# Conditioned transformer layer with biased attention, feed-forward network and expert adapters

A Trainium2 kernel in raw Bass, and a series of changes to it. Each change is traced through the code, then its result is given.

The kernel runs three blocks in turn: `setup_block` prepares conditioning values, `attention_block` treats the eight batches one per trip, and `network_block` treats them in four pairs. In attention, SP loads inputs and bias tiles, the tensor engine fills PSUM banks with scores, VectorE adds the bias and takes the row maximum, ScalarE applies `Exp`, and GpSimd splits the projections into three bf16 pieces and copies the values. The network block streams each pair through normalisation, a feed-forward network, two adapters and a rotation, with one set of buffers for each `u`. Ordering between engines is explicit: instructions raise semaphores, and `Count.at` turns a batch or pair index into the value a consumer waits for. Credited semaphores start ahead, so the first trip finds its buffers free.

## The inputs

The reference program's inputs, by name, type and shape:

~~~text
x: float32 [8, 512, 256]
itok_B_34_63: int32 [8]
fside_Bx16xSxS_0: float32 [8, 16, 512, 512]
itok_B_0_15: int32 [8]
condB_theta: float32 [8]
condB_phi: float32 [8]
mask_Bx1xSxS_bk0: bool [8, 1, 512, 512]
L0_cond_W_ada: float32 [256, 512]
L0_cond_b_ada: float32 [512]
L0_cond_Wq: float32 [256, 256]
L0_cond_bq: float32 [256]
L0_cond_Wk: float32 [256, 256]
L0_cond_bk: float32 [256]
L0_cond_Wv: float32 [256, 256]
L0_cond_bv: float32 [256]
L0_cond_Wo: float32 [256, 256]
L0_cond_bo: float32 [256]
L0_cond_W1: float32 [256, 1024]
L0_cond_b1: float32 [1024]
L0_cond_W2: float32 [1024, 256]
L0_cond_b2: float32 [256]
L0_cond_g2: float32 [256]
L0_cond_beta2: float32 [256]
L1_cond_down_W: float32 [64, 256]
L1_cond_down_b: float32 [64]
L1_cond_up_W: float32 [256, 64]
L1_cond_up_b: float32 [256]
L1_cond_expert_W: float32 [16, 64, 64]
L1_cond_expert_b: float32 [16, 64]
L1_cond_domain_emb: float32 [16, 64]
L1_cond_ln_gamma: float32 [256]
L1_cond_ln_beta: float32 [256]
L3_cond_down_W: float32 [64, 256]
L3_cond_down_b: float32 [64]
L3_cond_up_W: float32 [256, 64]
L3_cond_up_b: float32 [256]
L3_cond_expert_W: float32 [16, 64, 64]
L3_cond_expert_b: float32 [16, 64]
L3_cond_domain_emb: float32 [16, 64]
L3_cond_ln_gamma: float32 [256]
L3_cond_ln_beta: float32 [256]
~~~

## The kernel

This version passes the check below. Parts that the changes do not touch are left out, as marked.

~~~python
from contextlib import ExitStack
import numpy as np
import concourse.bass as bass
from concourse import mybir
F32 = mybir.dt.float32
BF16 = mybir.dt.bfloat16
I32 = mybir.dt.int32
U8 = mybir.dt.uint8
ALU = mybir.AluOpType
ACT = mybir.ActivationFunctionType
P = 128
B, S, D, H, HD, F = 8, 512, 256, 16, 16, 1024
A, E = 64, 16
QT = S // P
DC = D // P
FC = F // P
HC = H // DC
G = 4
NG = H // G
VW = 32
STEPS = H * QT
EPS = 1e-5
MASKED = -1e30
QPIECE = [0, 0, 1, 0, 2, 1, 1, 2]
KPIECE = [0, 1, 0, 2, 0, 1, 2, 1]
NP8 = len(QPIECE)
INPUTS = [
# ... lines 28 to 33 left out
BY_FEATURE = ("b_ada", "bq", "bk", "bo", "b1", "b2", "g2", "beta2")
def apart(eng, sem):
    eng.sem_inc(sem, 1)
class Count:
    def __init__(self, sem, per, ahead):
        self.sem, self.per, self.ahead = sem, per, ahead
    def at(self, b, k):
        return b * self.per + (self.ahead + k)
# ... lines 42 to 53 left out
def setup_block(nc, d, v, k):
    with ExitStack() as ctx:
        def sb(name, shape, dt=F32):
            return ctx.enter_context(nc.sbuf_tensor(name, shape, dt))
        def sem(name):
            return ctx.enter_context(nc.semaphore(name))
# ... lines 60 to 74 left out
        ada_ps = ctx.enter_context(nc.psum_tensor("ada_ps", [P, 4, B], F32))
# ... lines 76 to 106 left out
        def _(sp):
            for dst, src in conds:
                sp.dma_start(dst, src).then_inc(cond_in, 16)
            for dst, src in loads:
                sp.dma_start(dst, src).then_inc(loaded, 16)
            sp.wait_ge(clipped, 1)
            for b in range(B):
                e = sp.value_load(domi[0:1, b:b + 1], min_val=0, max_val=E - 1)
                for l, n in enumerate((1, 3)):
                    for dst, name in ((wsel[:, l, b, :], "expert_W"), (bsel[:, l, b:b + 1], "expert_b"),
                                      (dsel[:, l, b:b + 1], "domain_emb")):
                        src = d[f"L{n}_cond_{name}"]
                        if name == "expert_W":
                            src = src[bass.ds(e, 1)].rearrange("e i o -> (e i) o")
                        else:
                            src = src[bass.ds(e, 1)].rearrange("e a -> a e")
                        sp.dma_start(dst, src).then_inc(chosen, 16)
            sp.wait_ge(loaded, 16 * len(loads))
            sp.wait_ge(chosen, 16 * 6 * B)
        @block.vector
        def _(dve):
            n = [0]
            def link(ins):
                n[0] += 1
                ins.then_inc(dve_step, 1)
                dve.wait_ge(dve_step, n[0])
# ... lines 133 to 152 left out
            link(dve.tensor_scalar(arg[:, 1], tokf[:, 1], freq[:, 0:1], None, ALU.mult))
            link(dve.scalar_tensor_tensor(turns[:], arg[:], 1.0 / (2.0 * np.pi), quarter[:], ALU.mult, ALU.add))
            link(dve.tensor_scalar(turns[:], turns[:], 12582912.0, None, ALU.add))
            link(dve.tensor_scalar(turns[:], turns[:], -12582912.0, None, ALU.add))
            for part in TWO_PI_PARTS:
                link(dve.scalar_tensor_tensor(arg[:], turns[:], -part, arg[:], ALU.mult, ALU.add))
            link(dve.scalar_tensor_tensor(arg[:], quarter[:], 2.0 * np.pi, arg[:], ALU.mult, ALU.add))
            dve.tensor_scalar(arg[:], arg[:], 3.1415925, -3.1415925, ALU.min, ALU.max).then_inc(sines, 1)
            dve.wait_ge(sines, 2)
# ... lines 162 to 178 left out
        def _(act):
            act.wait_ge(sines, 1)
            act.activation(k["trig"][:], arg[:], ACT.Sin).then_inc(sines, 1)
            act.wait_ge(sines, 2)
            act.activation(emb[:], k["trig"][:, 0:2], ACT.Silu).then_inc(embedded, 1)
        @block.tensor
        def _(pe):
            pe.wait_ge(embedded, 1)
            pe.wait_ge(cond_in, 16 * len(conds))
            for c in range(4):
                for i in range(DC):
                    last = pe.matmul(ada_ps[:, c], w_ada[:, i, c * P:(c + 1) * P], emb[:, i],
                                     start=(i == 0), stop=(i == DC - 1))
            last.then_inc(ada_done, 1)
_c1 = 6.28125
_c2 = float(np.float32(np.round((2 * np.pi - _c1) * 2.0 ** 19) / 2.0 ** 19))
TWO_PI_PARTS = (_c1, _c2, 2 * np.pi - _c1 - _c2)
AHEAD = [("XT", 0, 9), ("XT", 1, 11), ("Q", 0, 13), ("Q", 1, 15), ("K", 0, 17), ("K", 1, 20)]
SPARE = AHEAD + [("O", 0, 23), ("V", 0, 26), ("V", 1, 29), ("O", 1, 38), ("O", 2, 54),
                 ("O", 3, STEPS), ("C", 0, STEPS), ("C", 1, STEPS), ("W", 0, STEPS), ("W", 1, STEPS)]
PROLOGUE = AHEAD + [("V", 0, 26), ("V", 1, 29)]
class SpareBanks:
    def __init__(self, kind):
        uses = dict(first=PROLOGUE, middle=SPARE, last=[u for u in SPARE if u[0] in "OCW"])[kind]
        self.kind = kind
        self.where = {u[:2]: (i % 2, i // 2) for i, u in enumerate(uses)}
        self.uses = uses
    def __contains__(self, use):
        return use in self.where
    def bank(self, use):
        return self.where[use][0]
    def before(self, use, b):
        k = self.where[use][1]
        return k if self.kind == "first" else b * (len(SPARE) // 2) + (len(PROLOGUE) // 2 + k)
    def after(self, use, b):
        return self.before(use, b) + 1
def attention_block(nc, d, v, k, x1_dram, pieces_dram):
    with ExitStack() as ctx:
        def sb(name, shape, dt=F32):
            return ctx.enter_context(nc.sbuf_tensor(name, shape, dt))
        def ps(name):
            return ctx.enter_context(nc.psum_tensor(name, [P, 512], F32))
        def sem(name):
            return ctx.enter_context(nc.semaphore(name))
        NB = 4
# ... lines 224 to 271 left out
        turned = Count(sem("turned"), STEPS, STEPS)
        evac = [Count(sem("evac_act"), STEPS // 2, STEPS // 2), Count(sem("evac_dve"), STEPS // 2, STEPS // 2)]
        weighed = Count(sem("weighed"), NG, NG)
        o_out = Count(sem("o_out"), NG, NG)
        normed = Count(sem("normed"), NG, NG)
        cont_done = Count(sem("cont_done"), DC, DC)
        x1_done = Count(sem("x1_done"), DC, DC)
        x1_out = Count(sem("x1_out"), 16, 16)
        credited = [scored, biased, exped, turned, *evac, weighed, o_out, normed, cont_done,
                    x1_done, x1_out]
        bias_in = [sem(f"bias_in{i}") for i in range(NB)]
        spare_full = [sem(f"spare_full{i}") for i in range(2)]
        dve_link = sem("dve_link")
        pool_link = sem("pool_link")
        dve_apart = sem("dve_apart")
        pool_apart = sem("pool_apart")
        sp_apart = sem("sp_apart")
        consts = sem("consts")
        block = ctx.enter_context(nc.Block())
        def read_of(use, b):
            what, i = use
            count = dict(XT=xt_done, Q=proj_done, K=proj_done, V=vst_done, O=normed, C=cont_done, W=x1_done)[what]
            return count.sem, count.at(b, i + 1 + (DC if what == "K" else 0))
        @block.sync
        def _(sp):
            for c in credited:
                sp.sem_inc(c.sem, c.ahead)
            bias_flat = v["bias"]
            def load_bias(b, h):
                sp.dma_start(bias[:, h % NB], bias_flat[:, bass.ds(b * H + h, 1)].rearrange("p o t k -> p (o t) k")
                             ).then_inc(bias_in[h % NB], 16)
            def load_x(b):
                sp.wait_ge(xhat_done.sem, xhat_done.at(b - 1, 1))
                apart(sp, sp_apart)
                sp.dma_start(xin[:], v["x"][:, bass.ds(b + 1, 1)].rearrange("p o t k -> p (o t) k")
                             ).then_inc(x_in.sem, 16)
                sp.wait_ge(mask_done.sem, mask_done.at(b - 1, QT))
                apart(sp, sp_apart)
                sp.dma_start(mraw[:], v["mask"][:, bass.ds(b + 1, 1)].rearrange("p o t k -> p (o t) k")
                             ).then_inc(mask_in.sem, 16)
            def store_pieces(b, first=False):
                if not first:
                    for c in range(DC):
                        sp.wait_ge(stack_in[c].sem, stack_in[c].at(b - 1, stack_in[c].per))
                for qk in range(2):
                    for c in range(DC):
                        sp.wait_ge(cut_done.sem, cut_done.at(b, 2 * qk + c + 1))
                        sp.dma_start(pieces_dram[:, qk, c], pieces[:, qk, :, c, :]).then_inc(pieces_out.sem, 16)
            def load_stack(b, c, first=False):
                sp.wait_ge(pieces_out.sem, pieces_out.at(b, 64))
                if not first:
                    sp.wait_ge(scored.sem, scored.at(b, STEPS // 2 * (c + 1)))
                for qk, (stack, piece) in enumerate(((stack_q, QPIECE), (stack_k, KPIECE))):
                    for i in range(NP8):
                        src = pieces_dram[:, qk, c, piece[i]].rearrange("(h e) t -> e h t", e=HD)
                        sp.dma_start(stack[i * HD:(i + 1) * HD, c * HC:(c + 1) * HC], src
                                     ).then_inc(stack_in[c].sem, 16)
            def store_x1(b):
                sp.wait_ge(x1_done.sem, x1_done.at(b, DC))
                apart(sp, sp_apart)
                sp.dma_start(x1_dram[bass.ds(b, 1)].rearrange("o p c t -> (o p) c t"), x1[:]
                             ).then_inc(x1_out.sem, 16)
            def iteration(b, last=False):
                if not last:
                    load_x(b)
                for h in range(H):
                    if not (last and h + NB >= H):
                        sp.wait_ge(biased.sem, biased.at(b, QT * (h + 1)))
                        apart(sp, sp_apart)
                        load_bias(b, h + NB)
                    if h == 6 and not last:
                        store_pieces(b)
                    if h == 8 and not last:
                        load_stack(b, 0)
                if not last:
                    load_stack(b, 1)
                store_x1(b)
            sp.dma_start(xin[:], v["x"][:, 0]).then_inc(x_in.sem, 16)
            sp.dma_start(mraw[:], v["mask"][:, 0]).then_inc(mask_in.sem, 16)
            for h in range(NB):
                load_bias(0, h)
            store_pieces(-1, first=True)
            load_stack(-1, 0, first=True)
            load_stack(-1, 1, first=True)
            with sp.Fori(0, B - 1) as b:
# ... lines 357 to 362 left out
            def spare_take(banks, use, b):
                at = banks.uses.index(next(u for u in banks.uses if u[:2] == use))
                if at >= 2:
                    pe.wait_ge(*read_of(banks.uses[at - 2][:2], b))
                elif banks.kind != "first":
                    pe.wait_ge(*read_of(("W", at), b - 1))
                    pe.wait_ge(*read_of(("V", at), b - 1))
                return spare[banks.bank(use)]
            def spare_give(banks, use, ins):
                ins.then_inc(spare_full[banks.bank(use)], 1)
# ... lines 373 to 443 left out
            def iteration(b, last=False):
                banks = SpareBanks("last" if last else "middle")
                for n in range(3):
                    scores(b, n)
                for n in range(STEPS):
                    if n + 3 < STEPS:
                        scores(b, n + 3)
                    if n % 16 == 1 and n > 16:
                        weigh(b, n // 16 - 1)
                    turn(b, n)
                    for use in banks.uses:
                        if use[2] == n:
                            spare_use(banks, use[:2], b)
                weigh(b, NG - 1)
                for use in banks.uses:
                    if use[2] == STEPS:
                        spare_use(banks, use[:2], b)
# ... lines 461 to 464 left out
                iteration(b)
            iteration(B - 1, last=True)
        @block.vector
        def _(dve):
            links = [0]
            per_link = [None]
            def link(b, ins):
                links[0] += 1
                ins.then_inc(dve_link, 1)
                dve.wait_ge(dve_link, links[0] if per_link[0] is None else b * per_link[0] + links[0])
            def add_bias(b, n):
                h, t = n // QT, n % QT
                if t == 0:
                    dve.wait_ge(bias_in[h % NB], b * (16 * H // NB) + 16 * (h // NB + 1))
                dve.wait_ge(scored.sem, scored.at(b, n + 1))
                dve.wait_ge(turned.sem, turned.at(b, n + 1 - 2 * QT))
                apart(dve, dve_apart)
                dve.tensor_tensor_reduce(out=prob[:, h % 2, t, :], in0=s_bank[n % 3][:, :],
                                         in1=bias[:, h % NB, t, :], scale=-1.0, scalar=3e38,
                                         op0=ALU.add, op1=ALU.min, accum_out=nmax[:, h % 2, t:t + 1]
                                         ).then_inc(biased.sem, 1)
            def take_turned(b, n):
                h, t = n // QT, n % QT
                dve.wait_ge(turned.sem, turned.at(b, n + 1))
                dve.wait_ge(weighed.sem, weighed.at(b, h // G))
                dve.tensor_copy(pt[:, h % G, :, t * P:(t + 1) * P],
                                t_bank[n % 2][:, :].rearrange("p (c q) -> p c q", c=QT)).then_inc(evac[1].sem, 1)
            def statistics(b):
                dve.wait_ge(x_in.sem, x_in.at(b, 16))
                for t in range(QT):
                    last = dve.bn_stats(stats[:, t], xin[:, t])
                link(b, last)
                apart(dve, dve_apart)
                for t in range(QT):
                    last = dve.bn_aggr(mv[:, t], stats[:, t])
                last.then_inc(stat_done.sem, 1)
            def normalise(b):
                dve.wait_ge(std_done.sem, std_done.at(b, 1))
                link(b, dve.reciprocal(rstd[:], std[:]))
                for t in range(QT):
                    last = dve.tensor_scalar(xhat[:, t], xin[:, t], mv[:, t, 0:1], rstd[:, t:t + 1],
                                             ALU.subtract, ALU.mult)
                last.then_inc(xhat_done.sem, 1)
            def spare_use(banks, use, b, first=False):
                what, i = use
                s = spare[banks.bank(use)]
                dve.wait_ge(spare_full[banks.bank(use)], banks.after(use, b))
                if what == "XT":
                    if i == 0 and not first:
# ... lines 514 to 543 left out
            def iteration(b, last=False):
                banks = SpareBanks("last" if last else "middle")
                for n in range(2):
                    add_bias(b, n)
                for n in range(STEPS + 1):
                    if n + 2 < STEPS:
                        add_bias(b, n + 2)
                    if n % 2 == 0 and n > 0:
                        take_turned(b, n - 1)
                    if not last and n == 4:
                        statistics(b)
                    if not last and n == 7:
                        normalise(b)
                    for use in banks.uses:
                        if use[2] + 1 == n and n <= STEPS - 1:
                            spare_use(banks, use[:2], b)
                for use in banks.uses:
                    if use[2] == STEPS:
                        spare_use(banks, use[:2], b)
# ... lines 563 to 569 left out
            for use in banks.uses:
                spare_use(banks, use[:2], -1, first=True)
            before = links[0]
            links_a, links_o = 2, NG
            per_link[0] = links_a + links_o
            with dve.Fori(0, B - 1) as b:
                iteration(b)
            assert links[0] - before == per_link[0]
            links[0] = before
            iteration(B - 1, last=True)
        @block.scalar
        def _(act):
            def exponent(b, n):
                h, t = n // QT, n % QT
                act.wait_ge(biased.sem, biased.at(b, n + 1))
                tile = prob[:, h % 2, t, :]
                act.activation(tile, tile, ACT.Exp, bias=nmax[:, h % 2, t:t + 1], scale=-1.0
                               ).then_inc(exped.sem, 1)
            def take_turned(b, n):
                h, t = n // QT, n % QT
                act.wait_ge(turned.sem, turned.at(b, n + 1))
                act.wait_ge(weighed.sem, weighed.at(b, h // G))
                act.copy(pt[:, h % G, :, t * P:(t + 1) * P],
                         t_bank[n % 2][:, :].rearrange("p (c q) -> p c q", c=QT)).then_inc(evac[0].sem, 1)
            def deviation(b):
                act.wait_ge(stat_done.sem, stat_done.at(b, 1))
                act.activation(std[:], mv[:, :, 1], ACT.Sqrt, bias=eps[:, 0:1]).then_inc(std_done.sem, 1)
            def take_context(b, g):
                act.wait_ge(weighed.sem, weighed.at(b, g + 1))
                act.wait_ge(normed.sem, normed.at(b, g))
                act.copy(osb[:], o_bank[:, :]).then_inc(o_out.sem, 1)
            def iteration(b, last=False):
                exponent(b, 0)
                for n in range(STEPS):
                    if n + 1 < STEPS:
                        exponent(b, n + 1)
                    if n % 2 == 1:
                        take_turned(b, n - 1)
                    if not last and n == 5:
                        deviation(b)
                    if n % 16 == 2 and n > 16:
                        take_context(b, n // 16 - 1)
                take_context(b, NG - 1)
            act.wait_ge(consts, 3)
            deviation(-1)
            with act.Fori(0, B - 1) as b:
                iteration(b)
            iteration(B - 1, last=True)
        @block.gpsimd
        def _(pool):
            links = [0]
            per_link = [None]
            def link(b, ins):
                links[0] += 1
                ins.then_inc(pool_link, 1)
                pool.wait_ge(pool_link, links[0] if per_link[0] is None else b * per_link[0] + links[0])
            def cut(b, u, first=False):
                qk, c = u // 2, u % 2
                pool.wait_ge(proj_done.sem, proj_done.at(b, u + 1))
                if u == 0 and not first:
                    pool.wait_ge(pieces_out.sem, pieces_out.at(b - 1, 64))
                high, mid, low = (pieces[:, qk, i, c, :] for i in range(3))
                apart(pool, pool_apart)
                link(b, pool.tensor_copy(high, proj[:, u % 2]))
                link(b, pool.tensor_tensor(rest[:], proj[:, u % 2], high, ALU.subtract))
                apart(pool, pool_apart)
                link(b, pool.tensor_copy(mid, rest[:]))
                pool.tensor_tensor(low, rest[:], mid, ALU.subtract).then_inc(cut_done.sem, 1)
                pool.wait_ge(cut_done.sem, cut_done.at(b, u + 1))
            def copy_values(b, g, first=False):
                if g == 0:
                    pool.wait_ge(vst_done.sem, vst_done.at(b, 2))
                if not first:
                    pool.wait_ge(weighed.sem, weighed.at(b, g + 1))
                apart(pool, pool_apart)
                for t in range(QT):
                    last = pool.tensor_copy(val[:, t, G * g:G * (g + 1), 0:HD],
                                            vst[:, t, G * HD * g:G * HD * (g + 1)].rearrange("p (j e) -> p j e", j=G))
                last.then_inc(val_done.sem, 1)
            def mask_term(b, t, first=False):
                if t == 0:
                    pool.wait_ge(mask_in.sem, mask_in.at(b, 16))
                if not first:
                    pool.wait_ge(scored.sem, scored.at(b, STEPS - QT + t + 1))
                apart(pool, pool_apart)
                pool.tensor_scalar(mterm[:, t, :], mraw[:, t, :], MASKED, None, ALU.mult).then_inc(mask_done.sem, 1)
            def keep_residual(b, first=False):
                pool.wait_ge(xt_done.sem, xt_done.at(b, DC))
                if not first:
                    pool.wait_ge(x1_done.sem, x1_done.at(b, DC))
                apart(pool, pool_apart)
                pool.tensor_copy(xres[:], xt[:]).then_inc(res_done.sem, 1)
            def iteration(b):
                for u in range(4):
                    cut(b, u)
                for g in range(NG - 1):
                    copy_values(b, g)
                for t in range(QT):
                    mask_term(b, t)
                copy_values(b, NG - 1)
                keep_residual(b)
            for t in range(QT):
                mask_term(-1, t, first=True)
            for u in range(4):
                cut(-1, u, first=True)
            pool.wait_ge(consts, 2)
            for g in range(NG):
                copy_values(-1, g, first=True)
            keep_residual(-1, first=True)
            before = links[0]
            per_link[0] = 3 * 4
            with pool.Fori(0, B - 1) as b:
                iteration(b)
            assert links[0] - before == per_link[0]
def network_block(nc, d, v, k, x1_dram):
    U = 2
    with ExitStack() as ctx:
        def sb(name, shape, dt=F32):
            return ctx.enter_context(nc.sbuf_tensor(name, shape, dt))
        def sem(name):
            return ctx.enter_context(nc.semaphore(name))
# ... lines 691 to 698 left out
        exp_out = sb("exp_out", [A, U, S])
        x3 = sb("x3", [P, U, DC, S])
        y = sb("y", [P, U, QT, D])
        y2 = sb("y2", [P, U, QT, D])
        z = sb("z", [P, U, QT, D])
        x4 = sb("x4", [P, U, DC, S])
        res = sb("res", [P, U, QT, D])
        stats = sb("stats3", [P, U, QT, 6])
        mv = sb("mv3", [P, U, QT, 2])
        std = sb("std3", [P, U, QT])
        rstd = sb("rstd3", [P, U, QT])
        eps = sb("eps3", [P, 1])
        ew = sb("ew", [A, U, 2, A])
        bank = [[ctx.enter_context(nc.psum_tensor(f"bank{u}{i}", [P, 512], F32)) for i in range(4)]
                for u in range(U)]
        N3 = 3
        x1_in = [Count(sem(f"x1_in{u}"), 16, 0) for u in range(U)]
        ew_done = Count(sem("ew_done"), U, 0)
        to_t = [Count(sem(f"to_t{i}"), U, 0) for i in range(N3)]
        stat_done = [Count(sem(f"stat_done{i}"), U, 0) for i in range(N3)]
        std_done = [Count(sem(f"std_done{i}"), U, 0) for i in range(N3)]
        norm_done = [Count(sem(f"norm_done{i}"), U, U if i == 2 else 0) for i in range(N3)]
        to_f = [Count(sem(f"to_f{i}"), U, 0) for i in range(2)]
        ht_done = Count(sem("ht_done"), U, 0)
        w1_done = Count(sem("w1_done"), U * FC, 0)
        gt_done = Count(sem("gt_done"), U * FC, 0)
        w2_done = Count(sem("w2_done"), U, 0)
        x2_done = Count(sem("x2_done"), U, U)
        down_done = [Count(sem(f"down_done{i}"), U, 0) for i in range(2)]
        hid_done = [Count(sem(f"hid_done{i}"), U, 0) for i in range(2)]
        expert_done = [Count(sem(f"expert_done{i}"), U, U if i == 1 else 0) for i in range(2)]
        exp_done = [Count(sem(f"exp_done{i}"), U, 0) for i in range(2)]
        up_done = [Count(sem(f"up_done{i}"), U, 0) for i in range(2)]
        x3_done = [Count(sem(f"x3_done{i}"), U, 0) for i in range(2)]
        z_done = Count(sem("z_done"), U, 0)
        x4_done = Count(sem("x4_done"), U, 0)
        res_done = Count(sem("out_made"), U, 0)
        stored = [Count(sem(f"stored{u}"), 16, 16) for u in range(U)]
        scaled = Count(sem("scaled"), U, U)
        credited = [norm_done[2], x2_done, expert_done[1], *stored, scaled]
        eps_set = sem("eps_set")
        weights_in = sem("weights_in")
        dve_link = sem("dve_link3")
        dve_apart = sem("dve_apart3")
        pool_apart = sem("pool_apart3")
        sp_apart = sem("sp_apart3")
        pe_apart = sem("pe_apart3")
        block = ctx.enter_context(nc.Block())
        PAIRS = B // U
        @block.sync
        def _(sp):
            for c in credited:
                sp.sem_inc(c.sem, c.ahead)
            sp.dma_start(w1[:], v["W1"]).then_inc(weights_in, 16)
            sp.dma_start(w2[:], v["W2"]).then_inc(weights_in, 16)
            with sp.Fori(0, PAIRS) as j:
                for u in range(U):
                    sp.wait_ge(x2_done.sem, x2_done.at(j - 1, u + 1))
                    apart(sp, sp_apart)
                    sp.dma_start(x1s[:, u], x1_dram[bass.ds(j * U + u, 1)].rearrange("o p c t -> (o p) c t")
                                 ).then_inc(x1_in[u].sem, 16)
                for u in range(U):
                    sp.wait_ge(res_done.sem, res_done.at(j, u + 1))
                    apart(sp, sp_apart)
                    sp.dma_start(v["out"][:, bass.ds(j * U + u, 1)].rearrange("p o t k -> p (o t) k"), res[:, u]
                                 ).then_inc(stored[u].sem, 16)
            for u in range(U):
                sp.wait_ge(stored[u].sem, stored[u].at(PAIRS - 1, 16))
        @block.tensor
        def _(pe):
            ident = k["ident"]
            def to_tokens(j, u, i, src):
                for t in range(QT):
                    for c in range(DC):
                        at = (t % 2) * D + c * P
                        last = pe.transpose(bank[u][t // 2][:, at:at + P], src[:, u, c, t * P:(t + 1) * P], ident[:])
                last.then_inc(to_t[i].sem, 1)
            def to_features(j, u, i, src):
                for c in range(DC):
                    for t in range(QT):
                        last = pe.transpose(bank[u][2 + c][:, t * P:(t + 1) * P], src[:, u, t, c * P:(c + 1) * P],
                                            ident[:])
                last.then_inc(to_f[i].sem, 1)
            def down(j, u, l, src):
                for c in range(DC):
                    last = pe.matmul(bank[u][0][0:A, :], k["down_w"][:, l, c, :], src[:, u, c, :],
                                     start=(c == 0), stop=(c == DC - 1))
                last.then_inc(down_done[l].sem, 1)
            def expert(j, u, l):
                pe.wait_ge(hid_done[l].sem, hid_done[l].at(j, u + 1))
                pe.wait_ge(ew_done.sem, ew_done.at(j, u + 1))
                apart(pe, pe_apart)
                pe.matmul(bank[u][1][0:A, :], ew[:, u, l, :], hid[:, u, :], start=True, stop=True
                          ).then_inc(expert_done[l].sem, 1)
            def up(j, u, l):
                pe.wait_ge(exp_done[l].sem, exp_done[l].at(j, u + 1))
                for c in range(DC):
                    last = pe.matmul(bank[u][2 + c][:, :], k["up_w"][:, l, c * P:(c + 1) * P], exp_out[:, u, :],
                                     start=True, stop=True)
                last.then_inc(up_done[l].sem, 1)
            def adapter(j, l, src, ready):
                for u in range(U):
                    pe.wait_ge(ready.sem, ready.at(j, u + 1))
                    down(j, u, l, src)
                for u in range(U):
                    expert(j, u, l)
                for u in range(U):
                    up(j, u, l)
            with pe.Fori(0, PAIRS) as j:
                for u in range(U):
                    pe.wait_ge(x1_in[u].sem, x1_in[u].at(j, 16))
                    pe.wait_ge(norm_done[2].sem, norm_done[2].at(j - 1, u + 1))
                    to_tokens(j, u, 0, x1s)
                pe.wait_ge(weights_in, 32)
                for u in range(U):
                    pe.wait_ge(norm_done[0].sem, norm_done[0].at(j, u + 1))
                    to_features(j, u, 0, xh)
                for u in range(U):
                    pe.wait_ge(ht_done.sem, ht_done.at(j, u + 1))
                    for f in range(FC):
                        if f >= 2:
                            pe.wait_ge(gt_done.sem, gt_done.at(j, u * FC + f - 1))
                        for c in range(DC):
                            last = pe.matmul(bank[u][f % 2][:, :], w1[:, c, f * P:(f + 1) * P], ht[:, u, c, :],
                                             start=(c == 0), stop=(c == DC - 1))
                        last.then_inc(w1_done.sem, 1)
                for u in range(U):
# ... lines 826 to 831 left out
                    last.then_inc(w2_done.sem, 1)
                adapter(j, 0, x2, x2_done)
                for u in range(U):
                    pe.wait_ge(x3_done[0].sem, x3_done[0].at(j, u + 1))
# ... lines 836 to 842 left out
                    to_tokens(j, u, 2, x3)
        @block.vector
        def _(dve):
            links = [0]
            PER_LINK = U * (2 * N3 + 3)
            def link(j, ins):
                links[0] += 1
                ins.then_inc(dve_link, 1)
                dve.wait_ge(dve_link, j * PER_LINK + links[0])
            def tile(u, t):
                return bank[u][t // 2][:, (t % 2) * D:(t % 2 + 1) * D]
            def statistics(j, u, i):
                dve.wait_ge(to_t[i].sem, to_t[i].at(j, u + 1))
                for t in range(QT):
                    last = dve.bn_stats(stats[:, u, t], tile(u, t))
                link(j, last)
                apart(dve, dve_apart)
                for t in range(QT):
                    last = dve.bn_aggr(mv[:, u, t], stats[:, u, t])
                last.then_inc(stat_done[i].sem, 1)
            def normalise(j, u, i, dst):
                dve.wait_ge(std_done[i].sem, std_done[i].at(j, u + 1))
                link(j, dve.reciprocal(rstd[:, u], std[:, u]))
                for t in range(QT):
                    last = dve.tensor_scalar(dst[:, u, t], tile(u, t), mv[:, u, t, 0:1], rstd[:, u, t:t + 1],
                                             ALU.subtract, ALU.mult)
                last.then_inc(norm_done[i].sem, 1)
            def add(j, u, ready, bias, res, dst, done):
                dve.wait_ge(ready.sem, ready.at(j, u + 1))
                for c in range(DC):
                    last = dve.scalar_tensor_tensor(dst[:, u, c], bank[u][2 + c][:, :], bias[:, c:c + 1], res[:, u, c],
                                                    ALU.add, ALU.add)
                last.then_inc(done.sem, 1)
            def take_expert(j, u, l):
                dve.wait_ge(expert_done[l].sem, expert_done[l].at(j, u + 1))
                dve.tensor_scalar(exp_out[:, u], bank[u][1][0:A, :], k["expert_b"][:, l, bass.ds(j * U + u, 1)], None,
                                  ALU.add).then_inc(exp_done[l].sem, 1)
            def rotate(j, u):
                dve.wait_ge(norm_done[1].sem, norm_done[1].at(j, u + 1))
                gamma = k["gamma"][:, 0:1].to_broadcast([P, QT, D])
                beta = k["beta"][:, 0:1].to_broadcast([P, QT, D])
# ... lines 884 to 886 left out
                def coef(i):
                    return k["rot"][:, i, bass.ds(j * U + u, 1)]
                dve.tensor_scalar(tmp[:, :, 0:2], src[:, :, 0:2], coef(0), None, ALU.mult)
                link(j, dve.tensor_scalar(tmp[:, :, 2:4], src[:, :, 2:4], coef(3), None, ALU.mult))
                for e, other, c in ((0, 1, 1), (1, 0, 2), (2, 3, 4), (3, 2, 5)):
                    last = dve.scalar_tensor_tensor(dst[:, :, e], src[:, :, other], coef(c), tmp[:, :, e],
                                                    ALU.mult, ALU.add)
                last.then_inc(z_done.sem, 1)
            def adapter(j, l, res):
                for u in range(U):
                    take_expert(j, u, l)
                for u in range(U):
                    add(j, u, up_done[l], k["up_b"][:, l], res, x3, x3_done[l])
                for u in range(U):
                    statistics(j, u, l + 1)
            dve.memset(eps[:], EPS).then_inc(eps_set, 1)
            with dve.Fori(0, PAIRS) as j:
                for u in range(U):
                    statistics(j, u, 0)
                for u in range(U):
                    dve.wait_ge(scaled.sem, scaled.at(j - 1, u + 1))
                    normalise(j, u, 0, xh)
                for u in range(U):
                    add(j, u, w2_done, k["b2"], x1s, x2, x2_done)
                adapter(j, 0, x2)
                for u in range(U):
                    normalise(j, u, 1, y)
                    rotate(j, u)
                adapter(j, 1, x4)
                for u in range(U):
                    normalise(j, u, 2, xh)
            assert links[0] == PER_LINK
        @block.scalar
        def _(act):
            def deviation(j, i):
                for u in range(U):
                    act.wait_ge(stat_done[i].sem, stat_done[i].at(j, u + 1))
                    act.activation(std[:, u], mv[:, u, :, 1], ACT.Sqrt, bias=eps[:, 0:1]).then_inc(std_done[i].sem, 1)
            def adapter(j, l):
                for u in range(U):
                    act.wait_ge(down_done[l].sem, down_done[l].at(j, u + 1))
                    act.activation(hid[:, u], bank[u][0][0:A, :], ACT.Gelu, bias=k["down_b"][:, l:l + 1]
                                   ).then_inc(hid_done[l].sem, 1)
            act.wait_ge(eps_set, 1)
            with act.Fori(0, PAIRS) as j:
                deviation(j, 0)
                for u in range(U):
                    act.wait_ge(to_f[0].sem, to_f[0].at(j, u + 1))
                    for c in range(DC):
                        last = act.activation(ht[:, u, c], bank[u][2 + c][:, :], ACT.Identity,
                                              bias=k["beta2"][:, c:c + 1], scale=k["g2"][:, c:c + 1])
                    last.then_inc(ht_done.sem, 1)
                for u in range(U):
                    for f in range(FC):
                        act.wait_ge(w1_done.sem, w1_done.at(j, u * FC + f + 1))
                        act.activation(gt[:, u, f], bank[u][f % 2][:, :], ACT.Gelu_apprx_sigmoid,
                                       bias=k["b1"][:, f:f + 1]).then_inc(gt_done.sem, 1)
                adapter(j, 0)
                deviation(j, 1)
                for u in range(U):
                    act.wait_ge(to_f[1].sem, to_f[1].at(j, u + 1))
                    for c in range(DC):
                        last = act.copy(x4[:, u, c], bank[u][2 + c][:, :])
                    last.then_inc(x4_done.sem, 1)
                adapter(j, 1)
                deviation(j, 2)
        @block.gpsimd
        def _(pool):
            with pool.Fori(0, PAIRS) as j:
                for u in range(U):
                    pool.wait_ge(expert_done[1].sem, expert_done[1].at(j - 1, u + 1))
                    apart(pool, pool_apart)
                    pool.tensor_copy(ew[:, u], k["expert_w"][:, :, bass.ds(j * U + u, 1)].rearrange(
                        "p l o a -> p l (o a)")).then_inc(ew_done.sem, 1)
                for u in range(U):
                    pool.wait_ge(norm_done[2].sem, norm_done[2].at(j, u + 1))
                    pool.wait_ge(stored[u].sem, stored[u].at(j - 1, 16))
                    pool.tensor_tensor(res[:, u], xh[:, u], k["gamma"][:, 1:2].to_broadcast([P, QT, D]), ALU.mult
                                       ).then_inc(scaled.sem, 1)
                    pool.wait_ge(scaled.sem, scaled.at(j, u + 1))
                    pool.tensor_tensor(res[:, u], res[:, u], k["beta"][:, 1:2].to_broadcast([P, QT, D]), ALU.add
                                       ).then_inc(res_done.sem, 1)
def build(nc, d):
    v = load_layouts(d)
    x1_dram = nc.dram_tensor("x1_dram", [B, P, DC, S], F32, kind="Internal").ap()
    pieces_dram = nc.dram_tensor("pieces_dram", [2, DC, 3, P, S], BF16, kind="Internal").ap()
    pieces_dram = pieces_dram.rearrange("q c i p t -> p q c i t")
    with ExitStack() as ctx:
        def sb(name, shape, dt=F32):
            return ctx.enter_context(nc.sbuf_tensor(name, shape, dt))
        k = dict(
            ident=sb("ident", [P, P]), ident_bf=sb("ident_bf", [P, P], BF16),
            wq=sb("wq", [P, DC, D]), wk=sb("wk", [P, DC, D]), wv=sb("wv", [P, DC, D]), wo=sb("wo", [P, DC, D]),
# ... lines 980 to 987 left out
        setup_block(nc, d, v, k)
        attention_block(nc, d, v, k, x1_dram, pieces_dram)
        network_block(nc, d, v, k, x1_dram)
def kernel(**inputs):
    import concourse.bacc as bacc
    from concourse.bass_utils import run_bass_kernel_spmd
    nc = bacc.Bacc("TRN2", target_bir_lowering=False, num_devices=1)
    arrays = {}
    for name in INPUTS:
        a = np.asarray(inputs[name])
        if name.endswith("down_W") or name.endswith("up_W"):
            a = a.T
        elif name.endswith("expert_W"):
            a = a.transpose(0, 2, 1)
        elif name.endswith("up_b") or name in ["L0_cond_" + w for w in BY_FEATURE]:
            a = a.reshape(-1, P).T
        arrays[name] = np.ascontiguousarray(a)
    arrays["ident"] = np.eye(P, dtype=np.float32)
    half = D // 2
    freq = np.exp(np.arange(half, dtype=np.float32) * np.float32(-np.log(10000.0) / (half - 1)))
    arrays["freq"] = freq.astype(np.float32).reshape(P, 1)
    d = {name: nc.dram_tensor("in_" + name, a.shape, mybir.dt.from_np(a.dtype), kind="ExternalInput").ap()
         for name, a in arrays.items()}
    d["out"] = nc.dram_tensor("out", (B, S, D), F32, kind="ExternalOutput").ap()
    build(nc, d)
    r = run_bass_kernel_spmd(nc, [{"in_" + n: a for n, a in arrays.items()}], core_ids=[0])
    return r.results[0]["out"]
~~~

## The check

Each version is built for the chip and then run in the instruction-level simulator with its race detector on. The run must end, and the outputs must be finite and agree with the reference within bounds. A version can fail by a data race (a PSUM bank conflict among them), a semaphore race, a deadlock, NaN or inf, wrong values, a read of memory that it has not written, or a refusal by the build. The simulator fills memory that was never written with NaN and refuses most reads of bytes that still belong to an earlier tile.

## Change 1, to the kernel above

~~~diff
--- before.py
+++ after.py
@@ -856,7 +856,6 @@
                 for t in range(QT):
                     last = dve.bn_stats(stats[:, u, t], tile(u, t))
                 link(j, last)
-                apart(dve, dve_apart)
                 for t in range(QT):
                     last = dve.bn_aggr(mv[:, u, t], stats[:, u, t])
                 last.then_inc(stat_done[i].sem, 1)
@@ -904,7 +903,6 @@
                 for u in range(U):
                     statistics(j, u, 0)
                 for u in range(U):
-                    dve.wait_ge(scaled.sem, scaled.at(j - 1, u + 1))
                     normalise(j, u, 0, xh)
                 for u in range(U):
                     add(j, u, w2_done, k["b2"], x1s, x2, x2_done)
@@ -952,6 +950,7 @@
                 deviation(j, 2)
         @block.gpsimd
         def _(pool):
+            links = [0]
             with pool.Fori(0, PAIRS) as j:
                 for u in range(U):
                     pool.wait_ge(expert_done[1].sem, expert_done[1].at(j - 1, u + 1))
~~~

The change drops `apart(dve, dve_apart)` from `statistics` and the wait on `scaled` before `normalise(j, u, 0, xh)` in `network_block`, and adds an unused `links` list to the GpSimd program. Two things are to be checked: whether `bn_aggr` reads `stats` only after every `bn_stats` write has landed, and whether GpSimd has finished reading `xh[:, u]` for the previous pair before `normalise` overwrites it.

In `statistics` the four `bn_stats` are followed by `link(j, last)`, which raises `dve_link` on the fourth and then issues `dve.wait_ge(dve_link, j * PER_LINK + links[0])`. `apart` is one `eng.sem_inc(sem, 1)` and holds no wait. The Trainium skill's page "VectorE: DVE Perf Modes" states that a semaphore or one intervening Vector op removes the stale read between two ops. The fourth write has the semaphore, and the wait on it covers the three earlier `bn_stats` of the same engine too, so `bn_aggr` reads finished `stats`.

GpSimd reads `xh[:, u]` in its first `tensor_tensor`, waits for `scaled`, and only its second op raises `res_done`. SP waits for `res_done` up to 2(j - 1) + 2 = 2j before it issues either load of pair j. Those loads raise `x1_in[u]`, PE's `to_tokens` then raises `to_t[0]`, `statistics(j, u, 0)` raises `stat_done[0]`, ScalarE raises `std_done[0]`, and `normalise` waits for that. The chain puts both reads of pair j - 1 before any overwrite of `xh`. The new `links` list emits no instruction.

Verdict: it passes the check.

Result: the version passed the check.

## Change 2, to the kernel above

This one passes the check and is taken as given; a later change starts from it.

~~~diff
--- before.py
+++ after.py
@@ -285,7 +285,6 @@
         pool_link = sem("pool_link")
         dve_apart = sem("dve_apart")
         pool_apart = sem("pool_apart")
-        sp_apart = sem("sp_apart")
         consts = sem("consts")
         block = ctx.enter_context(nc.Block())
         def read_of(use, b):
@@ -302,11 +301,9 @@
                              ).then_inc(bias_in[h % NB], 16)
             def load_x(b):
                 sp.wait_ge(xhat_done.sem, xhat_done.at(b - 1, 1))
-                apart(sp, sp_apart)
                 sp.dma_start(xin[:], v["x"][:, bass.ds(b + 1, 1)].rearrange("p o t k -> p (o t) k")
                              ).then_inc(x_in.sem, 16)
                 sp.wait_ge(mask_done.sem, mask_done.at(b - 1, QT))
-                apart(sp, sp_apart)
                 sp.dma_start(mraw[:], v["mask"][:, bass.ds(b + 1, 1)].rearrange("p o t k -> p (o t) k")
                              ).then_inc(mask_in.sem, 16)
             def store_pieces(b, first=False):
@@ -328,7 +325,6 @@
                                      ).then_inc(stack_in[c].sem, 16)
             def store_x1(b):
                 sp.wait_ge(x1_done.sem, x1_done.at(b, DC))
-                apart(sp, sp_apart)
                 sp.dma_start(x1_dram[bass.ds(b, 1)].rearrange("o p c t -> (o p) c t"), x1[:]
                              ).then_inc(x1_out.sem, 16)
             def iteration(b, last=False):
@@ -337,7 +333,6 @@
                 for h in range(H):
                     if not (last and h + NB >= H):
                         sp.wait_ge(biased.sem, biased.at(b, QT * (h + 1)))
-                        apart(sp, sp_apart)
                         load_bias(b, h + NB)
                     if h == 6 and not last:
                         store_pieces(b)
@@ -741,7 +736,6 @@
         dve_link = sem("dve_link3")
         dve_apart = sem("dve_apart3")
         pool_apart = sem("pool_apart3")
-        sp_apart = sem("sp_apart3")
         pe_apart = sem("pe_apart3")
         block = ctx.enter_context(nc.Block())
         PAIRS = B // U
@@ -754,12 +748,10 @@
             with sp.Fori(0, PAIRS) as j:
                 for u in range(U):
                     sp.wait_ge(x2_done.sem, x2_done.at(j - 1, u + 1))
-                    apart(sp, sp_apart)
                     sp.dma_start(x1s[:, u], x1_dram[bass.ds(j * U + u, 1)].rearrange("o p c t -> (o p) c t")
                                  ).then_inc(x1_in[u].sem, 16)
                 for u in range(U):
                     sp.wait_ge(res_done.sem, res_done.at(j, u + 1))
-                    apart(sp, sp_apart)
                     sp.dma_start(v["out"][:, bass.ds(j * U + u, 1)].rearrange("p o t k -> p (o t) k"), res[:, u]
                                  ).then_inc(stored[u].sem, 16)
             for u in range(U):
@@ -1001,6 +993,8 @@
             a = a.transpose(0, 2, 1)
         elif name.endswith("up_b") or name in ["L0_cond_" + w for w in BY_FEATURE]:
             a = a.reshape(-1, P).T
+        if a.dtype == np.bool_:
+            a = a.view(np.uint8)
         arrays[name] = np.ascontiguousarray(a)
     arrays["ident"] = np.eye(P, dtype=np.float32)
     half = D // 2
~~~

## Change 3, on top of change 2

~~~diff
--- before.py
+++ after.py
@@ -473,7 +473,6 @@
                     dve.wait_ge(bias_in[h % NB], b * (16 * H // NB) + 16 * (h // NB + 1))
                 dve.wait_ge(scored.sem, scored.at(b, n + 1))
                 dve.wait_ge(turned.sem, turned.at(b, n + 1 - 2 * QT))
-                apart(dve, dve_apart)
                 dve.tensor_tensor_reduce(out=prob[:, h % 2, t, :], in0=s_bank[n % 3][:, :],
                                          in1=bias[:, h % NB, t, :], scale=-1.0, scalar=3e38,
                                          op0=ALU.add, op1=ALU.min, accum_out=nmax[:, h % 2, t:t + 1]
@@ -489,7 +488,6 @@
                 for t in range(QT):
                     last = dve.bn_stats(stats[:, t], xin[:, t])
                 link(b, last)
-                apart(dve, dve_apart)
                 for t in range(QT):
                     last = dve.bn_aggr(mv[:, t], stats[:, t])
                 last.then_inc(stat_done.sem, 1)
@@ -624,10 +622,8 @@
                 if u == 0 and not first:
                     pool.wait_ge(pieces_out.sem, pieces_out.at(b - 1, 64))
                 high, mid, low = (pieces[:, qk, i, c, :] for i in range(3))
-                apart(pool, pool_apart)
                 link(b, pool.tensor_copy(high, proj[:, u % 2]))
                 link(b, pool.tensor_tensor(rest[:], proj[:, u % 2], high, ALU.subtract))
-                apart(pool, pool_apart)
                 link(b, pool.tensor_copy(mid, rest[:]))
                 pool.tensor_tensor(low, rest[:], mid, ALU.subtract).then_inc(cut_done.sem, 1)
                 pool.wait_ge(cut_done.sem, cut_done.at(b, u + 1))
@@ -636,7 +632,6 @@
                     pool.wait_ge(vst_done.sem, vst_done.at(b, 2))
                 if not first:
                     pool.wait_ge(weighed.sem, weighed.at(b, g + 1))
-                apart(pool, pool_apart)
                 for t in range(QT):
                     last = pool.tensor_copy(val[:, t, G * g:G * (g + 1), 0:HD],
                                             vst[:, t, G * HD * g:G * HD * (g + 1)].rearrange("p (j e) -> p j e", j=G))
~~~

The change removes the `apart` calls from `add_bias` and `statistics` on the Vector engine, and from `cut` and `copy_values` on GpSimd, in `attention_block`. Two things are to be checked: whether `tensor_tensor_reduce` in `add_bias` still starts only after its waits on `bias_in`, `scored` and `turned`, and whether `cut` writes `pieces` and reads `rest` only after the accesses its waits and `link` cover.

`add_bias` issues its `dve.wait_ge` calls on its own engine, directly ahead of `dve.tensor_tensor_reduce`. At a head's first step `bias_in[h % NB]` must reach 64b + 16(h // 4 + 1), which includes all 16 of this head's load. `scored.at(b, n + 1)` covers the tile in `s_bank[n % 3]`. `turned.at(b, n + 1 - 2 * QT)` is 64b + n + 57, of which 64 is credit, so step n - 8, the previous user of `prob[:, h % 2, t]`, is done. The removed `sem_inc` held none of these. In `statistics`, `link(b, last)` still waits before `bn_aggr`.

`cut` waits for `proj_done`, and at `u == 0` for `pieces_out.at(b - 1, 64)`, the four stores of 16 in `store_pieces`. A `link` with its own wait follows the write of `high`, of `rest` and of `mid`: three per cut, 12 per trip, as `per_link[0] = 3 * 4` counts. Each reader thus finds finished bytes in every GpSimd core's partitions. The last subtraction raises `cut_done`, which GpSimd awaits before the next cut rewrites `rest`. `copy_values` keeps its waits on `vst_done` and `weighed`.

Verdict: it passes the check.

Result: the version passed the check.

## Change 4, on top of change 3

~~~diff
--- before.py
+++ after.py
@@ -473,6 +473,7 @@
                     dve.wait_ge(bias_in[h % NB], b * (16 * H // NB) + 16 * (h // NB + 1))
                 dve.wait_ge(scored.sem, scored.at(b, n + 1))
                 dve.wait_ge(turned.sem, turned.at(b, n + 1 - 2 * QT))
+                apart(dve, dve_apart)
                 dve.tensor_tensor_reduce(out=prob[:, h % 2, t, :], in0=s_bank[n % 3][:, :],
                                          in1=bias[:, h % NB, t, :], scale=-1.0, scalar=3e38,
                                          op0=ALU.add, op1=ALU.min, accum_out=nmax[:, h % 2, t:t + 1]
@@ -641,13 +642,11 @@
                     pool.wait_ge(mask_in.sem, mask_in.at(b, 16))
                 if not first:
                     pool.wait_ge(scored.sem, scored.at(b, STEPS - QT + t + 1))
-                apart(pool, pool_apart)
                 pool.tensor_scalar(mterm[:, t, :], mraw[:, t, :], MASKED, None, ALU.mult).then_inc(mask_done.sem, 1)
             def keep_residual(b, first=False):
                 pool.wait_ge(xt_done.sem, xt_done.at(b, DC))
                 if not first:
                     pool.wait_ge(x1_done.sem, x1_done.at(b, DC))
-                apart(pool, pool_apart)
                 pool.tensor_copy(xres[:], xt[:]).then_inc(res_done.sem, 1)
             def iteration(b):
                 for u in range(4):
@@ -702,7 +701,7 @@
         bank = [[ctx.enter_context(nc.psum_tensor(f"bank{u}{i}", [P, 512], F32)) for i in range(4)]
                 for u in range(U)]
         N3 = 3
-        x1_in = [Count(sem(f"x1_in{u}"), 16, 0) for u in range(U)]
+        x1_in = Count(sem("x1_in"), U * 16, 0)
         ew_done = Count(sem("ew_done"), U, 0)
         to_t = [Count(sem(f"to_t{i}"), U, 0) for i in range(N3)]
         stat_done = [Count(sem(f"stat_done{i}"), U, 0) for i in range(N3)]
@@ -723,15 +722,12 @@
         z_done = Count(sem("z_done"), U, 0)
         x4_done = Count(sem("x4_done"), U, 0)
         res_done = Count(sem("out_made"), U, 0)
-        stored = [Count(sem(f"stored{u}"), 16, 16) for u in range(U)]
+        stored = Count(sem("stored"), U * 16, U * 16)
         scaled = Count(sem("scaled"), U, U)
-        credited = [norm_done[2], x2_done, expert_done[1], *stored, scaled]
+        credited = [norm_done[2], x2_done, expert_done[1], stored, scaled]
         eps_set = sem("eps_set")
         weights_in = sem("weights_in")
         dve_link = sem("dve_link3")
-        dve_apart = sem("dve_apart3")
-        pool_apart = sem("pool_apart3")
-        pe_apart = sem("pe_apart3")
         block = ctx.enter_context(nc.Block())
         PAIRS = B // U
         @block.sync
@@ -744,13 +740,12 @@
                 for u in range(U):
                     sp.wait_ge(x2_done.sem, x2_done.at(j - 1, u + 1))
                     sp.dma_start(x1s[:, u], x1_dram[bass.ds(j * U + u, 1)].rearrange("o p c t -> (o p) c t")
-                                 ).then_inc(x1_in[u].sem, 16)
+                                 ).then_inc(x1_in.sem, 16)
                 for u in range(U):
                     sp.wait_ge(res_done.sem, res_done.at(j, u + 1))
                     sp.dma_start(v["out"][:, bass.ds(j * U + u, 1)].rearrange("p o t k -> p (o t) k"), res[:, u]
-                                 ).then_inc(stored[u].sem, 16)
-            for u in range(U):
-                sp.wait_ge(stored[u].sem, stored[u].at(PAIRS - 1, 16))
+                                 ).then_inc(stored.sem, 16)
+            sp.wait_ge(stored.sem, stored.at(PAIRS - 1, U * 16))
         @block.tensor
         def _(pe):
             ident = k["ident"]
@@ -774,7 +769,6 @@
             def expert(j, u, l):
                 pe.wait_ge(hid_done[l].sem, hid_done[l].at(j, u + 1))
                 pe.wait_ge(ew_done.sem, ew_done.at(j, u + 1))
-                apart(pe, pe_apart)
                 pe.matmul(bank[u][1][0:A, :], ew[:, u, l, :], hid[:, u, :], start=True, stop=True
                           ).then_inc(expert_done[l].sem, 1)
             def up(j, u, l):
@@ -793,7 +787,7 @@
                     up(j, u, l)
             with pe.Fori(0, PAIRS) as j:
                 for u in range(U):
-                    pe.wait_ge(x1_in[u].sem, x1_in[u].at(j, 16))
+                    pe.wait_ge(x1_in.sem, x1_in.at(j, 16 * (u + 1)))
                     pe.wait_ge(norm_done[2].sem, norm_done[2].at(j - 1, u + 1))
                     to_tokens(j, u, 0, x1s)
                 pe.wait_ge(weights_in, 32)
@@ -843,7 +837,6 @@
                 for t in range(QT):
                     last = dve.bn_stats(stats[:, u, t], tile(u, t))
                 link(j, last)
-                apart(dve, dve_apart)
                 for t in range(QT):
                     last = dve.bn_aggr(mv[:, u, t], stats[:, u, t])
                 last.then_inc(stat_done[i].sem, 1)
@@ -942,12 +935,11 @@
             with pool.Fori(0, PAIRS) as j:
                 for u in range(U):
                     pool.wait_ge(expert_done[1].sem, expert_done[1].at(j - 1, u + 1))
-                    apart(pool, pool_apart)
                     pool.tensor_copy(ew[:, u], k["expert_w"][:, :, bass.ds(j * U + u, 1)].rearrange(
                         "p l o a -> p l (o a)")).then_inc(ew_done.sem, 1)
                 for u in range(U):
                     pool.wait_ge(norm_done[2].sem, norm_done[2].at(j, u + 1))
-                    pool.wait_ge(stored[u].sem, stored[u].at(j - 1, 16))
+                    pool.wait_ge(stored.sem, stored.at(j - 1, 16 * (u + 1)))
                     pool.tensor_tensor(res[:, u], xh[:, u], k["gamma"][:, 1:2].to_broadcast([P, QT, D]), ALU.mult
                                        ).then_inc(scaled.sem, 1)
                     pool.wait_ge(scaled.sem, scaled.at(j, u + 1))
~~~

The change restores `apart` in `add_bias`, removes it from `mask_term`, `keep_residual` and all of `network_block`, and replaces the per-`u` semaphores of `x1_in` and `stored` with one each. Two things are to be checked: whether `x1_in` at `16 * (u + 1)` means that `x1s[:, u]` has fully landed, and whether `stored` at `16 * (u + 1)` means that the store of `res[:, u]` has finished.

For each pair SP issues two loads, into `x1s[:, 0]` and `x1s[:, 1]`, and both now carry `.then_inc(x1_in.sem, 16)`. Only a wait on `x2_done` stands between them; at j = 0 it asks for 2, which the credit already gives, so both loads are in flight together. Each spans 128 partitions and runs on 16 engines. The Trainium skill's page "DMA: Bandwidth & Descriptors" states that every engine posts its own +1, and that early increments of a later DMA can fill the count of an earlier one. Nine from the first load and seven from the second make 16. PE's wait for `x1_in.at(0, 16)` then passes, and `to_tokens` transposes parts of `x1s[:, 0]` that have not landed.

`stored` also takes both stores of a pair on one semaphore. At j = 1, u = 0, GpSimd waits for 48: 32 of credit and 16 of the 32 that pair 0's two stores bring. At j = 0 the credit meets that wait, so the fault in `x1_in`, open in pair 0, comes first. The removed `apart` calls contain no wait.

Verdict: it fails with a semaphore race.

Result: the version failed with a semaphore race.

~~~text
SemaphoreRace: PE (I-5412) waits for semaphore $146 x1_in >= 16, which can be met by SP (I-4544) (incremented it to 16) and also by SP (I-4554) (incremented it to 32): on hardware the wait may pass after either.
~~~
